# Reordering the shared `misc` PSUM bank in the second half: query transposes, router logits and score maxima, with the matching Vector and Scalar order

A Trainium2 kernel in raw Bass, reviewed for correctness before it was run.

## The reference

~~~python
import numpy as np
import jax
import jax.numpy as jnp
def _softmax(x, axis=-1):
    return jax.nn.softmax(x, axis=axis)
def _gelu(x):
    return jax.nn.gelu(x, approximate=True)
def _silu(x):
    return jax.nn.silu(x)
def _sigmoid(x):
    return jax.nn.sigmoid(x)
def _layernorm(x, axis=-1, eps=1e-05):
    m = jnp.mean(x, axis=axis, keepdims=True)
    v = jnp.var(x, axis=axis, keepdims=True)
    return (x - m) / jnp.sqrt(v + eps)
def _scatter_add(tgt, idx, src, axis=0):
    return tgt.at[idx].add(src)
def _segment_sum(src, seg, n):
    return jax.ops.segment_sum(src, seg, n)
kernel_name = 'mk_seq_preln_d1_jaxref_r8_f59ed2'
def setup_inputs(seed: int=0):
    np.random.seed(seed)
    _w = jnp.asarray
    def _L0_attn_setup():
        import jax, jax.numpy as jnp
        import numpy as np
        NUM_HEADS = 16
        def _stablemax3_s(x):
            pos = 1.0 + x * (1.0 + 0.5 * x * (1.0 + x / 3.0))
            neg = 1.0 / (1.0 - x * (1.0 - 0.5 * x * (1.0 - x / 3.0)))
            return jnp.where(x >= 0, pos, neg)
        def stablemax3(logits, axis=-1):
            logits = logits - jnp.max(logits, axis=axis, keepdims=True)
            s = _stablemax3_s(logits)
            return s / jnp.sum(s, axis=axis, keepdims=True)
        key = jax.random.key(seed)
        k1, k2, k3 = jax.random.split(key, 3)
        B, S, D = (2, 256, 128)
        x = jax.random.normal(k1, (B, S, D), dtype=jnp.float32)
        w_qkv = jax.random.normal(k2, (3 * D, D), dtype=jnp.float32) * 0.02
        w_out = jax.random.normal(k3, (D, D), dtype=jnp.float32) * 0.02
        b_out = jnp.zeros((D,), dtype=jnp.float32)
        return {'x': x, 'w_qkv': w_qkv, 'w_out': w_out, 'b_out': b_out}
    _L0_attn_in = _L0_attn_setup()
    def _L0_ffn_setup():
        import jax, jax.numpy as jnp
        import numpy as np
        B, S, D, F, E, K = (4, 256, 128, 512, 4, 2)
        key = jax.random.key(seed)
        k = jax.random.split(key, 6)
        x = jax.random.normal(k[0], (B, S, D), jnp.float32)
        router_w = jax.random.normal(k[1], (D, E), jnp.float32) * D ** (-0.5)
        router_b = jnp.zeros((E,), jnp.float32)
        w1 = jax.random.normal(k[2], (E, D, F), jnp.float32) * 0.02
        w3 = jax.random.normal(k[3], (E, D, F), jnp.float32) * 0.02
        w2 = jax.random.normal(k[4], (E, F, D), jnp.float32) * 0.02
        return {'x': x, 'router_w': router_w, 'router_b': router_b, 'w1': w1, 'w3': w3, 'w2': w2}
    _L0_ffn_in = _L0_ffn_setup()
    _d = {'L0_attn_x': _L0_attn_in['x'], 'L0_attn_w_qkv': _L0_attn_in['w_qkv'], 'L0_attn_w_out': _L0_attn_in['w_out'], 'L0_attn_b_out': _L0_attn_in['b_out'], 'L0_ffn_router_w': _L0_ffn_in['router_w'], 'L0_ffn_router_b': _L0_ffn_in['router_b'], 'L0_ffn_w1': _L0_ffn_in['w1'], 'L0_ffn_w3': _L0_ffn_in['w3'], 'L0_ffn_w2': _L0_ffn_in['w2']}
    _x0 = _d['L0_attn_x']
    _d['L0_attn_x'] = jax.random.normal(jax.random.fold_in(jax.random.key(seed), 1), (32, 256, 128), dtype=_x0.dtype)
    del _x0
    return _d
def reference(L0_attn_x, L0_attn_w_qkv, L0_attn_w_out, L0_attn_b_out, L0_ffn_router_w, L0_ffn_router_b, L0_ffn_w1, L0_ffn_w3, L0_ffn_w2):
    def _L0_attn_ref(x, w_qkv, w_out, b_out):
        import jax, jax.numpy as jnp
        import numpy as np
        NUM_HEADS = 16
        def _stablemax3_s(x):
            pos = 1.0 + x * (1.0 + 0.5 * x * (1.0 + x / 3.0))
            neg = 1.0 / (1.0 - x * (1.0 - 0.5 * x * (1.0 - x / 3.0)))
            return jnp.where(x >= 0, pos, neg)
        def stablemax3(logits, axis=-1):
            logits = logits - jnp.max(logits, axis=axis, keepdims=True)
            s = _stablemax3_s(logits)
            return s / jnp.sum(s, axis=axis, keepdims=True)
        B, S, D = x.shape
        H = NUM_HEADS
        hd = D // H
        scale = hd ** (-0.5)
        qkv = x @ w_qkv.T
        qkv = qkv.reshape(B, S, 3, H, hd)
        qkv = jnp.transpose(qkv, (2, 0, 3, 1, 4))
        q, k, v = (qkv[0], qkv[1], qkv[2])
        attn = jnp.einsum('bhsd,bhtd->bhst', q, k) * scale
        attn = stablemax3(attn, axis=-1)
        out = jnp.einsum('bhst,bhtd->bhsd', attn, v)
        out = jnp.transpose(out, (0, 2, 1, 3)).reshape(B, S, D)
        return out @ w_out.T + b_out
    def _L0_ffn_ref(x, router_w, router_b, w1, w3, w2):
        import jax, jax.numpy as jnp
        import numpy as np
        B, S, D, F, E, K = (4, 256, 128, 512, 4, 2)
        b, s, d = x.shape
        T = b * s
        e = router_w.shape[1]
        xf = x.reshape(T, d)
        logits = xf @ router_w + router_b
        probs = jax.nn.softmax(logits, axis=-1)
        top_p, top_i = jax.lax.top_k(probs, K)
        top_p = top_p / jnp.sum(top_p, axis=-1, keepdims=True)
        gates = jnp.zeros((T, e), xf.dtype).at[jnp.arange(T)[:, None], top_i].add(top_p)
        h = jax.nn.silu(jnp.einsum('td,edf->etf', xf, w1)) * jnp.einsum('td,edf->etf', xf, w3)
        expert_out = jnp.einsum('etf,efd->etd', h, w2)
        out = jnp.einsum('te,etd->td', gates, expert_out)
        return out.reshape(b, s, d)
    x = L0_attn_x
    x = x + _L0_attn_ref(_layernorm(x, axis=-1), L0_attn_w_qkv, L0_attn_w_out, L0_attn_b_out)
    x = x + _L0_ffn_ref(_layernorm(x, axis=-1), L0_ffn_router_w, L0_ffn_router_b, L0_ffn_w1, L0_ffn_w3, L0_ffn_w2)
    return x
_drawn_inputs = setup_inputs
def setup_inputs(seed=0):
    import zlib
    import numpy as np
    out = dict(_drawn_inputs(seed))
    spreads = {'L0_attn_b_out': (0.0, 0.1), 'L0_ffn_router_b': (0.0, 0.8)}
    factors = {'L0_attn_w_qkv': 8.0,
     'L0_attn_w_out': 8.0,
     'L0_ffn_router_w': 8.0,
     'L0_ffn_w1': 6.373,
     'L0_ffn_w3': 6.343,
     'L0_ffn_w2': 6.352}
    for name, (base, spread) in spreads.items():
        noise = np.random.default_rng([zlib.crc32(name.encode()), seed]).standard_normal(out[name].shape)
        drawn = base * np.exp(spread * noise) if base else spread * noise
        out[name] = jnp.asarray(drawn.astype(out[name].dtype))
    for name, factor in factors.items():
        out[name] = (out[name] * factor).astype(out[name].dtype)
    return out
~~~

## The kernel before

This version passed the check below.

Parts that the change does not touch are left out, as marked.

~~~python
import concourse.bass as bass
from concourse import mybir
from contextlib import ExitStack
def attention_then_experts_kernel(nc: bass.Bass, x: bass.AP, w_qkv: bass.AP, w_out: bass.AP, b_out: bass.AP,
                                  router_w: bass.AP, router_b: bass.AP, w1: bass.AP, w3: bass.AP, w2: bass.AP,
                                  out: bass.AP):
    F32 = mybir.dt.float32
    F32R = mybir.dt.float32r
    ALU = mybir.AluOpType
    ACT = mybir.ActivationFunctionType
    AX = mybir.AxisListType
    B, S, D = x.shape
    E, _, F = w1.shape
    H = 16
    HD = D // H
    SCALE = float(HD) ** -0.5
    EPS = 1e-5
    C = S // 128
    G = H // 4
    FB = F // 128
    NB = E * FB
    U = G * C
    HALF = 64
    MROW = 124
    STEP = HALF // HD
    GP = H // 2
    UP = NB // 2
    scratch = nc.dram_tensor("qk_scratch", [4, 128, S], F32).ap()
    gate_scratch = nc.dram_tensor("gate_scratch", [128, C * E], F32).ap()
# ... lines 30 to 32 left out
    with ctx:
        def sb(name, shape, dt=F32):
            return ctx.enter_context(nc.sbuf_tensor(name, shape, dt))
        def sem(name):
            return ctx.enter_context(nc.semaphore(name))
# ... lines 38 to 100 left out
        sc = ctx.enter_context(nc.psum_tensor("sc", [128, 2, 4 * S], F32))
        up = ctx.enter_context(nc.psum_tensor("up", [128, 2, 2 * S], F32))
        up_b, up_a = up[:, 0, :], up[:, 1, :]
        pv = ctx.enter_context(nc.psum_tensor("pv", [128, 2, S], F32))
        misc = ctx.enter_context(nc.psum_tensor("misc", [128, 512], F32))
# ... lines 106 to 181 left out
        STACKED = 16 * 12
        RANK = 2 + E.bit_length() - 1
        GATE = 4
# ... lines 185 to 209 left out
        def _(sp):
# ... lines 211 to 232 left out
            def first_half(i, off):
# ... lines 234 to 239 left out
                if has(i, off + 2):
                    after(sp, xn_ok, xn_used)
                    sp.dma_start(x_in[:], batch_at(x, x_from)).then_inc(x_loaded, 16)
                if isinstance(i, int) and n == -2:
                    other_weights()
                if has(i, off - 2):
# ... lines 246 to 249 left out
                if has(i, off + 1):
# ... lines 251 to 256 left out
                    sp.wait_ge(qk_stored, stored_qk)
                    if isinstance(i, int) and 0 <= n + 1 < 2:
                        sp.wait_ge(blank[par], 2)
                    for r, part in enumerate((0, 0, 2, 2)):
                        if isinstance(i, int) and n == -1:
                            continue
                        sp.dma_start(q_stack[par][r::STEP, :, :].bitcast(F32),
                                     scratch[part].rearrange("(g e) t -> e g t", g=GP)).then_inc(stacked[par], 16)
                    for r, part in enumerate((1, 3, 1, 3)):
                        of_head = scratch[part].rearrange("(g j d) t -> j d g t", g=GP, j=2)
                        for j in range(2):
                            sp.dma_start(k_pad[par][HALF * j + r:HALF * (j + 1):STEP, :, j, :].bitcast(F32),
                                         of_head[j]).then_inc(stacked[par], 16)
                    if isinstance(i, int) and 0 <= n + 1 < 2:
                        for j in range(2):
                            sp.dma_start(k_pad[par][MROW + 2 * j:MROW + 2 * j + 2, :, j, :].bitcast(F32),
# ... lines 273 to 276 left out
            def second_half(i, off):
# ... lines 278 to 281 left out
                if has(i, off + 1):
                    par = (off + 1) % 2
                    sp.wait_ge(m_ok, m_split_at)
                    sp.dma_start(q_stack[par][MROW:, :, :].bitcast(F32), m_split[:]).then_inc(m_stacked[par], 16)
                if has(i, off - 2):
# ... lines 287 to 298 left out
        def _(pool):
            nc.gpsimd.memset(ident[:], 0.0).then_inc(consts_ok, 1)
            nc.gpsimd.memset(earlier[:], 1.0).then_inc(consts_ok, 1)
            nc.gpsimd.memset(eps_all[:], EPS)
# ... lines 303 to 306 left out
            pool.wait_ge(consts_ok, 3)
            nc.gpsimd.affine_select(out=ident[:], in_=ident[:], compare_op=ALU.not_equal, fill=1.0, base=0,
                                    pattern=[[-1, 128]], channel_multiplier=1).then_inc(ident_ok, 1)
            nc.gpsimd.affine_select(out=earlier[:], in_=earlier[:], compare_op=ALU.is_ge, fill=0.0, base=-1,
# ... lines 311 to 319 left out
            def first_half(i, off):
                if has(i, off + 1):
# ... lines 322 to 327 left out
                    nc.gpsimd.tensor_tensor(qk_split[:, 1, :], qk[:], qk_split[:, 0, :].bitcast(F32),
                                            ALU.subtract).then_inc(qk_ok, 1)
                if isinstance(i, int) and no(i, off) == -1:
                    blank_stacks(pool, 1)
                if has(i, off - 2):
# ... lines 333 to 336 left out
            def second_half(i, off):
                lo, hi = (0 if has(i, off - 1) else C), (2 * C if has(i, off + 2) else C)
                if lo < hi:
                    n = no(i, off)
# ... lines 341 to 349 left out
                if lo < hi:
# ... lines 351 to 360 left out
                    if has(i, off + 2):
                        after(pool, xnT_full, n + 2)
                    nc.gpsimd.tensor_tensor(rstd[:, s], rstd0[:, s], newton[:, s], ALU.mult).then_inc(rstd_ok, 1)
                    nc.gpsimd.drain()
                    for t in range(lo, hi):
                        dst, src = ((xn2[:, t, :], y_acc[(off - 1) % 2][:, t, :]) if t < C
                                    else (xn[:, t - C, :], x_in[:, t - C, :]))
                        ins = nc.gpsimd.tensor_scalar(dst, src, mean_var[:, t, 0:1], rstd[:, t:t + 1], ALU.subtract,
                                                      ALU.mult)
                        if t == C - 1:
                            ins.then_inc(xn2_ok, 1)
                        if t == 2 * C - 1:
                            ins.then_inc(xn_ok, 1)
                if has(i, off - 1):
                    m = no(i, off) - 1
                    pool.wait_ge(xn2_out, m + 1)
                    after(pool, b_full, UP * m)
                    nc.gpsimd.tensor_tensor(xn2_hi[:], xn2_T[:], zero[:].to_broadcast([128, S]),
# ... lines 379 to 392 left out
                    while j:
                        pool.wait_ge(rank_step, RANK * m + step)
                        dst = above[:, :, :, 0:j] if j > 1 else rank[:].unsqueeze(3)
                        nc.gpsimd.tensor_tensor(dst, above[:, :, :, 0:j], above[:, :, :, j:2 * j],
                                                ALU.add).then_inc(rank_step, 1)
                        j, step = j // 2, step + 1
                if isinstance(i, int) and no(i, off) == 0:
                    pool.wait_ge(ld_bias, 16 * 3)
                if has(i, off):
# ... lines 402 to 409 left out
        def _(act):
            def first_half(i, off):
                n = no(i, off)
                act.preload_act_table_set("silu_and_others")
                def square(u):
# ... lines 415 to 417 left out
                    act.wait_ge(w_full, k + 1)
                    after(act, poly_ok, k - 1 if u > 1 else k - u)
                    nc.scalar.activation(w_sq[:, u % 2, :], sc[:, u % 2, :], ACT.Square).then_inc(sq_ok, 1)
                def silu(u):
# ... lines 422 to 424 left out
                    act.wait_ge(a_full, k + 1)
                    after(act, hid_ok, k - 1 if u > 1 else k - u)
                    nc.scalar.activation(silu_a[:, u % 2, :], up_a[:], ACT.Silu).then_inc(silu_ok, 1)
                silu(0)
                if isinstance(i, int) and n == -1:
                    act.wait_ge(qk_stored, 16)
                    act.wait_ge(blank[0], 2)
# ... lines 432 to 448 left out
                if has(i, off - 1):
                    m = n - 1
                    act.wait_ge(attnT_full, m + 1)
                    after(act, res_full, m)
                    nc.scalar.copy(attn_T[:], misc[:, 0:S]).then_inc(attnT_ok, 1)
                silu(5)
                square(6)
# ... lines 456 to 458 left out
            def second_half(i, off):
                n = no(i, off)
                act.preload_act_table_set("natural_log_exp_and_others")
                def log_of(g):
                    act.wait_ge(poly_ok, U * n + C * (g + 1))
                    nc.scalar.activation(poly[:, C * g:C * (g + 1), :], poly[:, C * g:C * (g + 1), :], ACT.Ln,
                                         bias=two[:]).then_inc(ln_ok, 1)
                def weights_of(g):
                    act.wait_ge(ln_ok, G * n + g + 1)
                    nc.scalar.activation(poly[:, C * g:C * (g + 1), :], poly[:, C * g:C * (g + 1), :], ACT.Exp,
                                         scale=-1.0).then_inc(p_ok, 1)
                if has(i, off):
                    log_of(0)
                lo, hi = (0 if has(i, off - 1) else C), (2 * C if has(i, off + 2) else C)
                if lo < hi:
                    k = n + 2
                    s = slice(lo, hi)
                    act.wait_ge(var_ok, k + 1)
                    nc.scalar.activation(ln_var[:, s], var_eps[:, s], ACT.Ln).then_inc(lnv_ok, 1)
                    act.wait_ge(lnv_ok, k + 1)
                    after(act, rstd_ok, k)
                    nc.scalar.activation(rstd0[:, s], ln_var[:, s], ACT.Exp, scale=-0.5).then_inc(rstd0_ok, 1)
                for g in range(G):
                    if has(i, off) and g < G - 1:
                        log_of(g + 1)
                    if has(i, off):
                        weights_of(g)
                    if g == G - 1 and has(i, off - 1):
                        m = n - 1
                        act.wait_ge(shift_ok, m + 1)
                        after(act, gates_ok, GATE * m)
                        nc.scalar.activation(exp_l[:], shifted[:], ACT.Exp).then_inc(exp_ok, 1)
            act.wait_ge(consts_v, 4)
            over_batches(act, first_half, second_half)
        @block.vector
        def _(dve):
            nc.vector.memset(two[:], 2.0).then_inc(consts_v, 1)
            for par in range(2):
                nc.vector.memset(v_pad[par][:], 0.0)
            nc.vector.memset(gates[0][:], 0.0).then_inc(consts_v, 1)
            dve.wait_ge(consts_v, 2)
            for par in range(2):
                nc.vector.memset(v_pad[par][:, :, :, 16 + HD], 1.0).then_inc(consts_v, 1)
            dve.wait_ge(wT_full, 1)
            by_part = misc[:].rearrange("p (s d) -> p s d", s=4)
            for part, factor in ((0, 1.0), (1, -SCALE), (2, 1.0), (3, 1.0)):
                nc.vector.tensor_scalar(proj_T[:, part, :], by_part[:, part, :], factor, None,
                                        ALU.mult).then_inc(proj_ok, 1)
            def split_weights(k, hi, lo, raw):
                nc.vector.tensor_copy(hi, raw).then_inc(split_ok, 1)
                dve.wait_ge(split_ok, 2 * k + 1)
                nc.vector.tensor_tensor(lo, raw, hi.bitcast(F32), ALU.subtract).then_inc(split_ok, 1)
            def split_w1():
                dve.wait_ge(ld_experts, 16 * 3)
                split_weights(0, w1_hi[:].rearrange("p e f -> p (e f)"), w1_lo[:].rearrange("p e f -> p (e f)"),
                              poly[:, 0:2, :].rearrange("p a n -> p (a n)"))
            def split_w3():
                split_weights(1, w3_hi[:].rearrange("p e f -> p (e f)"), w3_lo[:].rearrange("p e f -> p (e f)"),
                              poly[:, 2:4, :].rearrange("p a n -> p (a n)"))
            def first_half(i, off):
# ... lines 519 to 527 left out
                def polynomial(u):
# ... lines 529 to 532 left out
                    nc.vector.scalar_tensor_tensor(poly[:, u, :], w_sq[:, u % 2, :], 3.0, sc[:, u % 2, :],
                                                   ALU.add, ALU.mult).then_inc(poly_ok, 1)
                if isinstance(i, int) and n == -1:
                    dve.wait_ge(ld_bias, 16 * 3)
                if isinstance(i, int) and n == 0:
                    split_w3()
                def values_copied():
# ... lines 540 to 542 left out
                    nc.vector.tensor_copy(v_pad[par][:, :, :, 16:16 + HD],
                                          misc[:, 0:C * D].rearrange("p (c h d) -> p c h d", c=C, d=HD)).then_inc(v_ok, 1)
                def normalized():
                    m = n - 1
                    by_head = misc[:].rearrange("p (a j b e) -> p a j b e", a=C * G // 2, j=4, e=16)
                    dve.wait_ge(oq_full, m + 1)
                    nc.vector.reciprocal(den_r[:], misc[:].rearrange("p (h e) -> p h e", e=16)[:, :, HD]).then_inc(den_ok, 1)
                    dve.wait_ge(den_ok, m + 1)
                    after(dve, attnT_full, m)
# ... lines 552 to 558 left out
                def attention_added():
# ... lines 560 to 563 left out
                    for c in range(C):
                        nc.vector.tensor_tensor(y_acc[par][:, c, :], misc[:, c * D:(c + 1) * D],
                                                x_resb[:, c, :], ALU.add).then_inc(y_ok, 1)
                def input_statistics():
# ... lines 568 to 570 left out
                for u in range(U):
                    if u == 0 and has(i, off - 2):
                        hidden(0)
                    if u == 1 and has(i, off + 1):
                        values_copied()
                    if u == 3 and has(i, off + 2):
                        input_statistics()
                    if u == U - 1 and has(i, off - 1):
                        attention_added()
                    if has(i, off):
                        polynomial(u)
                    if u > 0 and has(i, off - 2):
                        hidden(u)
                    if u == 3 and has(i, off - 1):
                        normalized()
                if isinstance(i, int) and n == -1:
                    split_w1()
            def second_half(i, off):
                n = no(i, off)
                def router_T():
# ... lines 591 to 593 left out
                    after(dve, lg_full, m)
                    nc.vector.tensor_copy(xn2_T[:], misc[:, 0:S]).then_inc(xn2_out, 1)
                def statistics():
                    lo, hi = (0 if has(i, off - 1) else C), (2 * C if has(i, off + 2) else C)
                    k = n + 2
                    if lo < hi:
                        if has(i, off - 1):
                            dve.wait_ge(y_ok, C * n)
                        after(dve, xn_ok, min(n + 2, B) if isinstance(i, int) else n + 2)
                        after(dve, xn2_ok, n - 1)
                        for c in range(C if has(i, off - 1) else 0):
                            nc.vector.bn_stats(stats[:, c, :], y_acc[(off - 1) % 2][:, c, :])
                        nc.vector.drain()
                        for s in range(lo, hi):
                            last = nc.vector.bn_aggr(mean_var[:, s, :], stats[:, s, :])
                        last.then_inc(agg_ok, 1)
                def scores_max(u):
                    g, c = u // C, u % C
                    dve.wait_ge(s_full, U * (n + 1) + u + 1)
                    by_row = mx[:, c, :].rearrange("p (j a) -> p j a", j=2)
                    nc.vector.tensor_reduce(by_row[:, :, 2 * g:2 * g + 2],
                                            sc[:, u % 2, :].rearrange("p (j k t) -> p j k t", j=2, k=2), AX.X, ALU.min,
                                            negate=True).then_inc(s_used, 1)
                def queries_and_keys_copied():
                    m = n + 2
                    dve.wait_ge(qk_full, m + 1)
                    after(dve, qk_ok, m)
                    nc.vector.tensor_copy(qk[:], misc[:]).then_inc(qk_out, 1)
                def queries_T():
                    m = n + 2
                    dve.wait_ge(xnT_full, m + 1)
                    after(dve, v_full, m)
                    nc.vector.tensor_copy(xn_T[:], misc[:, 0:S]).then_inc(xnT_ok, 1)
                def experts_added():
                    m, par = n - 2, off % 2
                    dve.wait_ge(down_full, m + 1)
                    nc.vector.tensor_tensor(y_acc[par][:], up[:, :, 0:D], y_acc[par][:], ALU.add).then_inc(acc_ok, 1)
                def route_logits():
                    m = n - 1
                    dve.wait_ge(lg_full, m + 1)
                    after(dve, gates_ok, GATE * m)
                    for c in range(C):
                        last = nc.vector.tensor_tensor(logits[:, c, :], misc[:, c * E:(c + 1) * E], router_b_all[:],
                                                       ALU.add)
                    last.then_inc(lg_ok, 1)
                    dve.wait_ge(lg_ok, m + 1)
                    nc.vector.tensor_reduce(top_l[:], logits[:], AX.X, ALU.max).then_inc(top_ok, 1)
                    dve.wait_ge(top_ok, m + 1)
                    after(dve, exp_ok, m)
                    nc.vector.tensor_tensor(shifted[:], logits[:], top_l[:].unsqueeze(2).to_broadcast([128, C, E]),
                                            ALU.subtract).then_inc(shift_ok, 1)
                def split_maxima():
                    m = n + 1
                    rows = mx[:].rearrange("p c (j g) -> p c j g", j=2)
                    dve.wait_ge(s_used, U * (m + 1))
                    after(dve, mT_full, m)
                    nc.vector.tensor_scalar(mx_split[:, :, :, 0, :], rows, 1.0, None, ALU.add).then_inc(mx_hi_ok, 1)
                    dve.wait_ge(mx_hi_ok, m + 1)
                    nc.vector.scalar_tensor_tensor(mx_split[:, :, :, 1, :], rows, 1.0,
                                                   mx_split[:, :, :, 0, :].bitcast(F32), ALU.add,
                                                   ALU.subtract).then_inc(mx_ok, 1)
                def maxima_out():
                    m = n + 1
                    dve.wait_ge(mT_full, m + 1)
                    after(dve, m_stacked[off % 2], pair_count(i, off, 16))
                    nc.vector.tensor_copy(m_split[:], misc[0:2 * H, 0:S]).then_inc(m_ok, 1)
                def compare():
                    for c in range(C):
                        l_j = logits[:, c, :].unsqueeze(1).to_broadcast([128, E, E])
                        l_i = logits[:, c, :].unsqueeze(2).to_broadcast([128, E, E])
                        nc.vector.tensor_tensor(above[:, c], l_j, l_i, ALU.is_gt)
                        last = nc.vector.tensor_tensor(equal[:, c], l_j, l_i, ALU.is_equal)
                    last.then_inc(compared, 1)
                def gate_step(k):
                    m, par = n - 1, (off - 1) % 2
                    if k == 0:
                        dve.wait_ge(rank_step, RANK * (m + 1))
                        dve.wait_ge(exp_ok, m + 1)
                        op = nc.vector.scalar_tensor_tensor(chosen[:], rank[:], 1.5, exp_l[:], ALU.is_lt, ALU.mult)
                    if k == 1:
                        dve.wait_ge(gates_ok, GATE * m + 1)
                        op = nc.vector.tensor_reduce(chosen_sum[:], chosen[:], AX.X, ALU.add)
                    if k == 2:
                        dve.wait_ge(gates_ok, GATE * m + 2)
                        op = nc.vector.reciprocal(chosen_r[:], chosen_sum[:])
                    if k == 3:
                        dve.wait_ge(gates_ok, GATE * m + 3)
                        after(dve, gates_out, 16 * (m - 1))
                        op = nc.vector.tensor_tensor(gates[par][:], chosen[:],
                                                     chosen_r[:].unsqueeze(2).to_broadcast([128, C, E]), ALU.mult)
                    op.then_inc(gates_ok, 1)
                statistics()
                for u in range(U):
                    if u == 6 and has(i, off - 1):
                        router_T()
                    if has(i, off + 1):
                        scores_max(u)
                if has(i, off + 1):
                    split_maxima()
                if has(i, off - 2):
                    experts_added()
                if has(i, off + 1):
                    maxima_out()
                if has(i, off - 1):
                    route_logits()
                    compare()
                if has(i, off + 2):
                    queries_T()
                    queries_and_keys_copied()
                if has(i, off - 1):
                    for k in range(GATE):
                        gate_step(k)
            dve.wait_ge(consts_ok, 4)
            dve.wait_ge(consts_v, 4)
            over_batches(dve, first_half, second_half)
        @block.tensor
        def _(pe):
            pe.wait_ge(ident_ok, 1)
            pe.wait_ge(ld_proj, 16 * 2)
            for s in range(4):
                last = nc.tensor.transpose(misc[:, s * D:(s + 1) * D], poly[:, 4, s * D:(s + 1) * D], ident[:])
            last.then_inc(wT_full, 1)
            pe.wait_ge(proj_ok, 4)
            def exact(dst, lhs, rhs):
                terms = ((0, 0), (0, 1), (1, 0))
                for k, (a, b) in enumerate(terms):
                    last = nc.tensor.matmul(dst, lhs[a], rhs[b], start=(k == 0), stop=(k == len(terms) - 1))
                return last
            def weighted_values(i, off, g):
                n, par = no(i, off), off % 2
                pe.wait_ge(p_ok, G * n + g + 1)
                if g == 0:
                    pe.wait_ge(v_ok, n + 1)
                    after(pe, o_ok, n)
                    if has(i, off - 2):
                        pe.wait_ge(hid_ok, UP * (n - 1))
                first = 16 - 16 * (g % 2)
                for c in range(C):
                    for j in range(4):
                        at = (2 * (j % 2) + j // 2) * S
                        last = nc.tensor.matmul(pv[32 * j:32 * j + 32, g // 2, :],
                                                v_pad[par][:, c, 4 * g + j, first:first + 32],
                                                poly[:, C * g + c, at:at + S], start=(g % 2 == 0 and c == 0),
                                                stop=(g % 2 == 1 and c == C - 1))
                last.then_inc(pv_full, 1)
            def up(u, dst, hi, lo, full):
# ... lines 740 to 752 left out
            def up_b_unit(i, off, u):
                m = no(i, off)
                if u < 3:
                    after(pe, hid_ok, UP * m + u)
                elif u == 3:
                    pe.wait_ge(o_ok, min(m + 2, B) if isinstance(i, int) else m + 2)
                else:
                    pe.wait_ge(hid_ok, UP * m + u - 1)
                if u == 0:
                    after(pe, acc_ok, m)
                up(u, b_bank[u], w3_hi, w3_lo, b_full)
            def distances(i, off, u):
                m, par = no(i, off), off % 2
                g, c = u // C, u % C
                if u < 2:
                    pe.wait_ge(s_used, U * (m + 1) - 1 + u)
                else:
                    pe.wait_ge(poly_ok, U * m + u - 1)
                if u == 0:
                    pe.wait_ge(m_stacked[par], pair_count(i, off, 16))
                    if isinstance(i, int) and 0 <= m < 2:
                        pe.wait_ge(ones_in[par], 32)
                for k in range(2):
                    for j in range(2):
                        at = (2 * j + k) * S
                        last = nc.tensor.matmul(sc[:, u % 2, at:at + S],
                                                k_pad[par][:, 2 * g + k, j, c * 128:(c + 1) * 128],
                                                q_stack[par][:, 2 * g + k, :], start=True, stop=True)
                last.then_inc(w_full, 1)
            def first_half(i, off):
# ... lines 783 to 792 left out
                if has(i, off + 1):
                    m = n + 1
                    pe.wait_ge(qk_out, m + 1)
                    for c in range(C):
                        last = nc.tensor.matmul(misc[:, c * D:(c + 1) * D], xn_T[:, c * 128:(c + 1) * 128],
                                                proj_T[:, 2, :], start=True, stop=True)
                    last.then_inc(v_full, 1)
                if has(i, off - 1):
# ... lines 801 to 804 left out
                if has(i, off - 1):
                    m = n - 1
                    pe.wait_ge(o_ok, m + 1)
                    if has(i, off + 1):
                        pe.wait_ge(v_ok, n + 2)
                    else:
                        pe.wait_ge(lg_ok, m)
                        if has(i, off):
                            pe.wait_ge(m_ok, n + 1)
                    for c in range(C):
                        for a in range(G // 2):
                            at = (c * G // 2 + a) * 128
                            last = nc.tensor.transpose(misc[:, at:at + 128], o_T[:, a, c * 128:(c + 1) * 128], ident[:])
                    last.then_inc(oq_full, 1)
                distance(3)
# ... lines 820 to 823 left out
                if has(i, off - 1):
                    m = n - 1
                    pe.wait_ge(attn_ok, m + 1)
                    for c in range(C):
                        last = nc.tensor.transpose(misc[:, c * 128:(c + 1) * 128], attn[:, c, :], ident[:])
                    last.then_inc(attnT_full, 1)
                ups(5)
                distance(6)
                if has(i, off - 1):
                    m = n - 1
                    pe.wait_ge(attnT_ok, m + 1)
                    for c in range(C):
                        last = nc.tensor.matmul(misc[:, c * D:(c + 1) * D], attn_T[:, c * 128:(c + 1) * 128],
                                                proj_T[:, 3, :], start=True, stop=True)
                    last.then_inc(res_full, 1)
                ups(6)
                distance(7)
                ups(7)
            def second_half(i, off):
                n = no(i, off)
                if isinstance(i, int) and n == 0:
                    pe.wait_ge(split_ok, 4)
                    pe.wait_ge(ld_experts, 16 * 3)
                    pe.wait_ge(ld_bias, 16 * 3)
                def scores(u):
                    m, par = n + 1, (off + 1) % 2
                    g, c = u // C, u % C
                    if u < 2:
                        after(pe, poly_ok, U * m - 1 + u)
                        if u == 0:
                            pe.wait_ge(stacked[par], pair_count(i, off + 1, STACKED))
                    else:
                        pe.wait_ge(s_used, U * m + u - 1)
                    for k in range(2):
                        for j in range(2):
                            at, rows = (2 * j + k) * S, slice(HALF * j, HALF * j + 60)
                            last = nc.tensor.matmul(sc[:, u % 2, at:at + S],
                                                    q_stack[par][rows, 2 * g + k, c * 128:(c + 1) * 128],
                                                    k_pad[par][rows, 2 * g + k, j, :], start=True, stop=True)
                    last.then_inc(s_full, 1)
                def down(e, c):
                    if not has(i, off - 2):
                        return
                    m = n - 2
                    if e == 0:
                        if c == 0:
                            pe.wait_ge(hid_ok, UP * (m + 1) - 1)
                        else:
                            pe.wait_ge(silu_ok, UP * (m + 1))
                    pe.wait_ge(gated, UP * m + FB // 2 * (e + 1))
                    for f in range(FB):
                        last = nc.tensor.matmul((up_b, up_a)[c][:, 0:D], hid[:, FB * e + f, c * 128:(c + 1) * 128],
                                                w2_sb[:, FB * e + f, :], start=(e == 0 and f == 0),
                                                stop=(e == E - 1 and f == FB - 1))
                    if e == E - 1 and c == C - 1:
                        last.then_inc(down_full, 1)
                def score(u):
                    if has(i, off + 1):
                        scores(u)
                def maxima_T():
                    pe.wait_ge(mx_ok, n + 2)
                    if has(i, off - 1):
                        pe.wait_ge(xn2_out, n)
                    else:
                        pe.wait_ge(v_ok, n + 2)
                    for c in range(C):
                        last = nc.tensor.transpose(misc[0:2 * H, c * 128:(c + 1) * 128],
                                                   mx_split[:, c].rearrange("p j h g -> p (j h g)").bitcast(F32), ident[:])
                    last.then_inc(mT_full, 1)
                def queries_operand():
                    m = n + 2
                    pe.wait_ge(xn_ok, m + 1)
                    if has(i, off - 1):
                        pe.wait_ge(lg_ok, n)
                    elif has(i, off + 1):
                        pe.wait_ge(m_ok, n + 2)
                    for c in range(C):
                        last = nc.tensor.transpose(misc[:, c * 128:(c + 1) * 128], xn[:, c, :], ident[:])
                    last.then_inc(xnT_full, 1)
                def queries_and_keys():
                    m = n + 2
                    pe.wait_ge(xnT_ok, m + 1)
                    nc.tensor.matmul(misc[:, 0:S], proj_T[:, 0, :], xn_T[:], start=True, stop=True)
                    nc.tensor.matmul(misc[:, S:2 * S], proj_T[:, 1, :], xn_T[:], start=True,
                                     stop=True).then_inc(qk_full, 1)
                def router_operand():
                    m = n - 1
                    pe.wait_ge(xn2_ok, m + 1)
                    pe.wait_ge(y_ok, C * (m + 1))
                    for c in range(C):
                        last = nc.tensor.transpose(misc[:, c * 128:(c + 1) * 128], xn2[:, c, :], ident[:])
                    last.then_inc(xn2T_full, 1)
                def router_logits():
                    m = n - 1
                    pe.wait_ge(xn2_out, m + 1)
                    if has(i, off + 1):
                        pe.wait_ge(m_ok, n + 2)
                    for c in range(C):
                        cs = slice(c * 128, (c + 1) * 128)
                        last = nc.tensor.matmul(misc[:, c * E:(c + 1) * E], xn2_T[:, cs], rw[:], start=True, stop=True)
                    last.then_inc(lg_full, 1)
                down(0, 0)
                score(0)
                score(1)
                down(0, 1)
                down(1, 0)
                score(2)
                score(3)
                down(1, 1)
                down(2, 0)
                score(4)
                score(5)
                down(2, 1)
                if has(i, off - 1):
                    router_operand()
                down(3, 0)
                score(6)
                score(7)
                down(3, 1)
                if has(i, off):
                    weighted_values(i, off, 0)
                    weighted_values(i, off, 1)
                if has(i, off + 1):
                    maxima_T()
                if has(i, off - 1):
                    up_a_unit(i, off - 1, 0)
                    router_logits()
                    up_b_unit(i, off - 1, 0)
                if has(i, off + 2):
                    queries_operand()
                if has(i, off):
                    weighted_values(i, off, 2)
                if has(i, off + 2):
                    queries_and_keys()
            over_batches(pe, first_half, second_half)
_INS = ['L0_attn_x', 'L0_attn_w_qkv', 'L0_attn_w_out', 'L0_attn_b_out', 'L0_ffn_router_w', 'L0_ffn_router_b',
        'L0_ffn_w1', 'L0_ffn_w3', 'L0_ffn_w2']
_OUTS = [((32, 256, 128), 'float32')]
def kernel(**inputs):
    import numpy as _np
    import concourse.bacc as _bacc
    from concourse import mybir as _mybir
    from concourse.bass_utils import run_bass_kernel_spmd as _run
    nc = _bacc.Bacc("TRN2", target_bir_lowering=False, num_devices=1)
    arrays, args = {}, []
    for name in _INS:
        a = _np.ascontiguousarray(inputs[name])
        arrays[f"in_{name}_dram"] = a
        args.append(nc.dram_tensor(f"in_{name}_dram", a.shape, _mybir.dt.from_np(a.dtype), kind="ExternalInput").ap())
    for i, (shape, dtype) in enumerate(_OUTS):
        dt = _mybir.dt.from_np(_np.dtype(dtype))
        args.append(nc.dram_tensor(f"out_{i}_dram", shape, dt, kind="ExternalOutput").ap())
    attention_then_experts_kernel(nc, *args)
    r = _run(nc, [arrays], core_ids=[0])
    got = tuple(r.results[0][f"out_{i}_dram"] for i in range(len(_OUTS)))
    return got[0]
~~~

## The change

The change starts the router and query work earlier in each second half. The query transposes move into the upper half of `misc`, right behind the router transposes. The router logits follow the last score block, and the maxima and the query/key products come after. On VectorE, `route_logits` is split into `biased_logits` and `shifted_logits` so that reads of `misc` fill gaps between `scores_max` units. On ScalarE the gate exponential runs before the last block of attention weights, so the gate chain finishes sooner.

~~~diff
--- before.py
+++ after.py
@@ -480,15 +480,15 @@
                     nc.scalar.activation(rstd0[:, s], ln_var[:, s], ACT.Exp, scale=-0.5).then_inc(rstd0_ok, 1)
                 for g in range(G):
                     if has(i, off) and g < G - 1:
                         log_of(g + 1)
-                    if has(i, off):
-                        weights_of(g)
                     if g == G - 1 and has(i, off - 1):
                         m = n - 1
                         act.wait_ge(shift_ok, m + 1)
                         after(act, gates_ok, GATE * m)
                         nc.scalar.activation(exp_l[:], shifted[:], ACT.Exp).then_inc(exp_ok, 1)
+                    if has(i, off):
+                        weights_of(g)
             act.wait_ge(consts_v, 4)
             over_batches(act, first_half, second_half)
         @block.vector
         def _(dve):
@@ -622,21 +622,23 @@
                 def queries_T():
                     m = n + 2
                     dve.wait_ge(xnT_full, m + 1)
                     after(dve, v_full, m)
-                    nc.vector.tensor_copy(xn_T[:], misc[:, 0:S]).then_inc(xnT_ok, 1)
+                    nc.vector.tensor_copy(xn_T[:], misc[:, S:2 * S]).then_inc(xnT_ok, 1)
                 def experts_added():
                     m, par = n - 2, off % 2
                     dve.wait_ge(down_full, m + 1)
                     nc.vector.tensor_tensor(y_acc[par][:], up[:, :, 0:D], y_acc[par][:], ALU.add).then_inc(acc_ok, 1)
-                def route_logits():
+                def biased_logits():
                     m = n - 1
                     dve.wait_ge(lg_full, m + 1)
                     after(dve, gates_ok, GATE * m)
                     for c in range(C):
                         last = nc.vector.tensor_tensor(logits[:, c, :], misc[:, c * E:(c + 1) * E], router_b_all[:],
                                                        ALU.add)
                     last.then_inc(lg_ok, 1)
+                def shifted_logits():
+                    m = n - 1
                     dve.wait_ge(lg_ok, m + 1)
                     nc.vector.tensor_reduce(top_l[:], logits[:], AX.X, ALU.max).then_inc(top_ok, 1)
                     dve.wait_ge(top_ok, m + 1)
                     after(dve, exp_ok, m)
@@ -685,21 +687,25 @@
                 statistics()
                 for u in range(U):
                     if u == 6 and has(i, off - 1):
                         router_T()
+                    if u == 6 and has(i, off + 2):
+                        queries_T()
+                    if u == 7 and has(i, off - 1):
+                        biased_logits()
                     if has(i, off + 1):
                         scores_max(u)
                 if has(i, off + 1):
                     split_maxima()
                 if has(i, off - 2):
                     experts_added()
+                if has(i, off - 1):
+                    shifted_logits()
                 if has(i, off + 1):
                     maxima_out()
                 if has(i, off - 1):
-                    route_logits()
                     compare()
                 if has(i, off + 2):
-                    queries_T()
                     queries_and_keys_copied()
                 if has(i, off - 1):
                     for k in range(GATE):
                         gate_step(k)
@@ -879,50 +885,50 @@
                         last.then_inc(down_full, 1)
                 def score(u):
                     if has(i, off + 1):
                         scores(u)
-                def maxima_T():
-                    pe.wait_ge(mx_ok, n + 2)
-                    if has(i, off - 1):
-                        pe.wait_ge(xn2_out, n)
-                    else:
-                        pe.wait_ge(v_ok, n + 2)
-                    for c in range(C):
-                        last = nc.tensor.transpose(misc[0:2 * H, c * 128:(c + 1) * 128],
-                                                   mx_split[:, c].rearrange("p j h g -> p (j h g)").bitcast(F32), ident[:])
-                    last.then_inc(mT_full, 1)
-                def queries_operand():
-                    m = n + 2
-                    pe.wait_ge(xn_ok, m + 1)
-                    if has(i, off - 1):
-                        pe.wait_ge(lg_ok, n)
-                    elif has(i, off + 1):
-                        pe.wait_ge(m_ok, n + 2)
-                    for c in range(C):
-                        last = nc.tensor.transpose(misc[:, c * 128:(c + 1) * 128], xn[:, c, :], ident[:])
-                    last.then_inc(xnT_full, 1)
-                def queries_and_keys():
-                    m = n + 2
-                    pe.wait_ge(xnT_ok, m + 1)
-                    nc.tensor.matmul(misc[:, 0:S], proj_T[:, 0, :], xn_T[:], start=True, stop=True)
-                    nc.tensor.matmul(misc[:, S:2 * S], proj_T[:, 1, :], xn_T[:], start=True,
-                                     stop=True).then_inc(qk_full, 1)
                 def router_operand():
                     m = n - 1
                     pe.wait_ge(xn2_ok, m + 1)
                     pe.wait_ge(y_ok, C * (m + 1))
                     for c in range(C):
                         last = nc.tensor.transpose(misc[:, c * 128:(c + 1) * 128], xn2[:, c, :], ident[:])
                     last.then_inc(xn2T_full, 1)
+                def queries_operand():
+                    m = n + 2
+                    pe.wait_ge(xn_ok, m + 1)
+                    if m > 0 if isinstance(i, int) else True:
+                        pe.wait_ge(v_ok, m)
+                    for c in range(C):
+                        last = nc.tensor.transpose(misc[:, S + c * 128:S + (c + 1) * 128], xn[:, c, :], ident[:])
+                    last.then_inc(xnT_full, 1)
                 def router_logits():
                     m = n - 1
                     pe.wait_ge(xn2_out, m + 1)
-                    if has(i, off + 1):
-                        pe.wait_ge(m_ok, n + 2)
+                    if has(i, off + 2):
+                        pe.wait_ge(xnT_ok, n + 3)
                     for c in range(C):
                         cs = slice(c * 128, (c + 1) * 128)
                         last = nc.tensor.matmul(misc[:, c * E:(c + 1) * E], xn2_T[:, cs], rw[:], start=True, stop=True)
                     last.then_inc(lg_full, 1)
+                def maxima_T():
+                    pe.wait_ge(mx_ok, n + 2)
+                    if has(i, off - 1):
+                        pe.wait_ge(lg_ok, n)
+                    elif has(i, off + 2):
+                        pe.wait_ge(xnT_ok, n + 3)
+                    for c in range(C):
+                        last = nc.tensor.transpose(misc[0:2 * H, c * 128:(c + 1) * 128],
+                                                   mx_split[:, c].rearrange("p j h g -> p (j h g)").bitcast(F32), ident[:])
+                    last.then_inc(mT_full, 1)
+                def queries_and_keys():
+                    m = n + 2
+                    pe.wait_ge(xnT_ok, m + 1)
+                    if has(i, off + 1):
+                        pe.wait_ge(m_ok, n + 2)
+                    nc.tensor.matmul(misc[:, 0:S], proj_T[:, 0, :], xn_T[:], start=True, stop=True)
+                    nc.tensor.matmul(misc[:, S:2 * S], proj_T[:, 1, :], xn_T[:], start=True,
+                                     stop=True).then_inc(qk_full, 1)
                 down(0, 0)
                 score(0)
                 score(1)
                 down(0, 1)
@@ -935,27 +941,29 @@
                 score(5)
                 down(2, 1)
                 if has(i, off - 1):
                     router_operand()
+                if has(i, off + 2):
+                    queries_operand()
                 down(3, 0)
                 score(6)
                 score(7)
+                if has(i, off - 1):
+                    router_logits()
                 down(3, 1)
                 if has(i, off):
                     weighted_values(i, off, 0)
                     weighted_values(i, off, 1)
                 if has(i, off + 1):
                     maxima_T()
                 if has(i, off - 1):
                     up_a_unit(i, off - 1, 0)
-                    router_logits()
+                if has(i, off + 2):
+                    queries_and_keys()
+                if has(i, off - 1):
                     up_b_unit(i, off - 1, 0)
-                if has(i, off + 2):
-                    queries_operand()
                 if has(i, off):
                     weighted_values(i, off, 2)
-                if has(i, off + 2):
-                    queries_and_keys()
             over_batches(pe, first_half, second_half)
 _INS = ['L0_attn_x', 'L0_attn_w_qkv', 'L0_attn_w_out', 'L0_attn_b_out', 'L0_ffn_router_w', 'L0_ffn_router_b',
         'L0_ffn_w1', 'L0_ffn_w3', 'L0_ffn_w2']
 _OUTS = [((32, 256, 128), 'float32')]
~~~

## The check

The check is the build for the chip, then a run in the instruction-level simulator with its race detector on. The run must end, and the outputs must be finite and agree with the reference within bounds. The ways it can end:

A. it passes
B. a data race: two accesses to the same memory (SBUF, PSUM or DRAM) that nothing orders, a PSUM bank conflict among them
C. a semaphore race: a wait that different increments can meet, or an increment or clear that is not ordered with a wait and can change what the wait sees
D. deadlock or hang: instructions wait on each other for ever, whether the build finds the cycle, the simulator stops, or the run times out
E. NaN or inf turns up in an output or on the way
F. wrong values: finite, but they differ from the reference by more than the check allows
G. a read of memory that was never written or still holds another tile's data, or an access out of bounds
H. the build refuses the kernel: no space, an operand or instruction that the hardware rules do not allow, or a check of the builder such as low-precision accumulation
I. the chip stops the program with an error

## The review, before the run

`misc` is `[128, 512]` F32, which is 2 KiB per partition: exactly one PSUM bank. Ordering must therefore hold for the whole bank, not only for equal columns. The Trainium skill page "PSUM — Partial Sum Buffer" says a TensorE write and a VectorE read in one bank and quadrant collide even at disjoint columns.

**New order on `misc` in second half n**
- PE: `router_operand` (0:256), `queries_operand` (256:512), `router_logits` (0:8), `maxima_T` (rows 0:32, 0:256), `queries_and_keys` (0:512).
- DVE: `router_T`, `queries_T`, `biased_logits`, `maxima_out`, `queries_and_keys_copied`.

**Handovers that hold**
- `attention_added` to `router_operand`: `pe.wait_ge(y_ok, C * (m + 1))`.
- `values_copied` to `queries_operand`: `pe.wait_ge(v_ok, m)` with m = n+2 covers batch n+1. At n = -2 the earlier `proj_ok` wait covers it.
- Both copies to `router_logits`: `xn2_out >= n` and `xnT_ok >= n+3`.
- `biased_logits` to `maxima_T`: `lg_ok >= n`. For n = -1 and 0 the `xnT_ok` branch applies, and `v_ok` was already waited on.
- `maxima_out` to `queries_and_keys`: `m_ok >= n+2`.
- `queries_and_keys_copied` to the next values product: `qk_out`.
- Tail: n = B-1 waits for `lg_ok >= B-2` and `m_ok >= B`; n = B waits for `lg_ok >= B-1`. Both suffice.

**The handover that does not hold**
- `router_operand` increments `xn2T_full`, and DVE may then run `nc.vector.tensor_copy(xn2_T[:], misc[:, 0:S])`.
- PE goes straight on to `queries_operand`, which waits only for `xn_ok` and `v_ok`. It then writes `misc[:, S + c * 128:S + (c + 1) * 128]` in the same bank and on all 128 partitions.
- Nothing makes PE wait for `xn2_out >= n` before this write. The first such wait is in `router_logits`, later.
- On the other side, `router_T` is unchanged. Three of its lines are not shown, but it cannot have waited for this trip's `xnT_full`: in the old order `queries_operand` came after `lg_ok`, so that would have deadlocked.
- Pool signals `xn_ok` only C = 2 `tensor_scalar` operations after `xn2_ok`, with no DVE copy in between. `xn_ok` therefore does not order the pair.
- The first exposed trip is n = 1, the first with both `has(i, off - 1)` and `has(i, off + 2)`. It recurs through n = B-3.
- The columns are disjoint, so values would look right. The fault is a bank conflict.
- The new `xnT_ok` wait in `router_logits` guards the same kind of disjoint-column pair, so the bank rule is applied there and missing here.
- In steady state PE may finish the transposes while DVE is still in `scores_max(5)`. That timing is luck and gives no ordering.

**Deadlock**
- `biased_logits` before `scores_max(7)` needs `lg_full`. `router_logits` follows `score(7)`, which needs only maxima 0 to 5, so there is no cycle.
- `shifted_logits` follows `experts_added`; `down(3, 1)` precedes the weighted values on PE.
- ScalarE waits for `shift_ok` before `weights_of(3)`. PE's second half uses only groups 0 to 2, so nothing before `shift_ok` needs group 3.
- `maxima_T` needs `mx_ok` and `lg_ok`, and both are produced without it.

**SBUF reuse**
- `xn_T` is overwritten after `v_full >= n+2`, and the older query/key products precede that on PE.
- `logits`, `shifted` and `exp_l` keep their `gates_ok` and `exp_ok` guards. The `lg_ok` wait moved with `shifted_logits`.

**Counts, shapes, numerics**
- One increment per batch on `xnT_ok`, `lg_ok`, `m_ok` and `v_ok`, matching the waits.
- `misc[:, S:2 * S]` is in bounds and written before it is read.
- Every write to `misc` in this half is a transpose or a `start=True, stop=True` matmul, so no partial sum is lost. The arithmetic is unchanged.

Least trusted place: `queries_operand` against `router_T`. The remaining doubt is whether the detector judges PSUM by bank or only by bytes.

A 26%, B 65%, C 1%, D 3%, E 1%, F 2%, G 1%, H 1%, I 0%

Forecast: B

## The result

The version failed with a data race.

~~~text
PsumBankConflict: PSUM bank conflict (core 0): DVE READ(misc) and the earlier PE WRITE(misc) both use PSUM bank 7, partitions 0-31, and nothing orders them: the earlier instruction is PE instruction #222 and engine DVE is only synchronized with PE instructions through #220. Two engines may not access one 2048-byte PSUM bank within the same 32-partition quadrant at the same time, reads included and whether or not their bytes overlap (here partitions 0-127 on PE and 0-127 on DVE): the bank is one single-ported RAM per partition and the hardware does not arbitrate. On trn2 the NEFF runs to completion and NRT reports TRAINIUM_NC_ERROR_TYPE_PSUM_COLLISION (NRT_EXEC_COMPLETED_WITH_ERR, code 1004), a colliding read can return corrupted data and a colliding Activation or DVE write is mostly dropped; measured for every pairing of a PE write, an Activation read or write and a DVE read or write in one block, clean across quadrants and across banks. Order the two with a semaphore wait, or put them on different banks. (neuron-cc's scheduler fences such pairs, in a pass concourse does not run; Tile serializes the accesses to each PSUM bank.)
Prior Instruction I-3307 :  PE Matmult out=[dt.float32@misc_set+384:[[512, 128], [1, 128]]] in=[dt.float32@ident_set:[[128, 128], [1, 128]], dt.float32@xn_set+128:[[256, 128], [1, 128]]] start_tensor_calc=True stop_tensor_calc=True is_transpose=True tile_size=(128, 128) tile_position=(0, 0)  update:S[xnT_full]++1
Current Instruction I-1975 : DVE TensorCopy wait:S[xn2T_full]>=1 out=[dt.float32@xn2_T_set:[[256, 128], [1, 256]]] in=[dt.float32@misc_set:[[512, 128], [1, 256]]]  update:S[xn2_out]++1
~~~

## The repair

A later version passed the same check. Against the failing version:

~~~diff
--- before.py
+++ after.py
@@ -584,18 +584,20 @@
                     if u == 3 and has(i, off - 1):
                         normalized()
                 if isinstance(i, int) and n == -1:
                     split_w1()
             def second_half(i, off):
                 n = no(i, off)
                 def router_T():
                     m = n - 1
                     dve.wait_ge(xn2T_full, m + 1)
+                    if has(i, off + 2):
+                        dve.wait_ge(xnT_full, n + 3)
                     after(dve, xn2_lo_ok, m)
                     after(dve, lg_full, m)
                     nc.vector.tensor_copy(xn2_T[:], misc[:, 0:S]).then_inc(xn2_out, 1)
                 def statistics():
                     lo, hi = (0 if has(i, off - 1) else C), (2 * C if has(i, off + 2) else C)
                     k = n + 2
                     if lo < hi:
                         if has(i, off - 1):
                             dve.wait_ge(y_ok, C * n)
@@ -890,20 +892,19 @@
                     m = n - 1
                     pe.wait_ge(xn2_ok, m + 1)
                     pe.wait_ge(y_ok, C * (m + 1))
                     for c in range(C):
                         last = nc.tensor.transpose(misc[:, c * 128:(c + 1) * 128], xn2[:, c, :], ident[:])
                     last.then_inc(xn2T_full, 1)
                 def queries_operand():
                     m = n + 2
                     pe.wait_ge(xn_ok, m + 1)
-                    if m > 0 if isinstance(i, int) else True:
-                        pe.wait_ge(v_ok, m)
+                    after(pe, v_ok, m)
                     for c in range(C):
                         last = nc.tensor.transpose(misc[:, S + c * 128:S + (c + 1) * 128], xn[:, c, :], ident[:])
                     last.then_inc(xnT_full, 1)
                 def router_logits():
                     m = n - 1
                     pe.wait_ge(xn2_out, m + 1)
                     if has(i, off + 2):
                         pe.wait_ge(xnT_ok, n + 3)
                     for c in range(C):
~~~

## Which parts matter

Each of these was run through the same check:

- only the part of the repair at lines 593 to 593 (from `after(dve, xn2_lo_ok, m)`) of the failing version: passed the check
- only the part of the repair at lines 899 to 900 (from `if m > 0 if isinstance(i, int) else True:`) of the failing version: failed with a data race, as before

## Why

`misc` is one PSUM bank: 512 fp32 columns make 2,048 bytes per partition. Allocated after `sc` (four banks), `up` (two) and `pv` (one), it would be bank 7, the bank the tool names.

**What the change took away.** Before it, `queries_operand` wrote `misc` only after `pe.wait_ge(lg_ok, n)` whenever `has(i, off - 1)` held. VectorE raises `lg_ok` after `router_T` in its own order, so the copy was finished by then. The change moved the transposes to the upper half of `misc`, right behind `router_operand`, and replaced that wait by `pe.wait_ge(v_ok, m)`. VectorE raises that count in the preceding first half, before `router_T`, so it says nothing about this trip's copy.

**The order of events.**
1. PE runs the two transposes of `router_operand`; the last raises `xn2T_full`.
2. PE passes the `xn_ok` and `v_ok` waits and writes `misc[:, S + c * 128:S + (c + 1) * 128]`. For c = 1 the offset is 256 + 128 = 384, the tool's `misc_set+384`. That instruction raises `xnT_full`.
3. VectorE runs `router_T` after `dve.wait_ge(xn2T_full, m + 1)` and reads `misc[:, 0:S]`.

The printed wait is `S[xn2T_full]>=1`, so m = 0 and n = 1, the first trip with both a router and a query operand.

VectorE is synchronized "only" through PE instruction #220, and the write is #222. That fits #220 as the last router transpose and #221 and #222 as the two query transposes. `router_T` also waits on `xn2_lo_ok` and `lg_full`, both for an earlier batch. The wait on this trip's `xnT_full` stands in `queries_T`, one copy too late. The columns 0:256 and 256:512 are disjoint, but the rule goes by bank and quadrant.

**The repair.** The two added lines in `router_T` are `if has(i, off + 2):` and `dve.wait_ge(xnT_full, n + 3)`. The transposes belong to batch n + 2 and raise the count once per batch, so n + 3 means that this trip's have finished. The copy now follows both pairs of transposes.

PE's next write to `misc` is `router_logits`, which already waits for `xn2_out` and `xnT_ok`, so the other side is closed too. This is a real ordering and cures the fault. Run alone, it passed.

No cycle arises. `queries_operand` needs `xn_ok`, fed by `statistics()`, and `v_ok`. VectorE does its part of both before `router_T`.

The other part rewrites the guarded `v_ok` wait as `after(pe, v_ok, m)`. Run alone it failed with the same data race, and the repair passes without it, so it has nothing to do with the fault.

**Not settled.** A wait on `xn2_out` in `queries_operand` before its writes should also order the pair; not run. The report shows a missing order, not that the two accesses overlap in time. What the repair costs in time is not shown.

## On a chip

Yes, whenever the two accesses overlap in time. The Trainium skill page "PSUM — Partial Sum Buffer" reports that a TensorE write against a VectorE read in one bank and quadrant raised `PSUM_COLLISION` (status 1004), disjoint columns included, and that colliding reads mostly return wrong data, so `xn2_T` could be corrupted. Whether this kernel's timing would make them overlap is not shown.

## The review in hindsight

The review was right in letter, pair of instructions and first trip. The deciding step was to size `misc` as "exactly one PSUM bank" and then to ask, for each neighbouring pair of users, for a wait that covers the whole bank. That exposed "Nothing makes PE wait for `xn2_out >= n` before this write."

It also closed the tempting exits. `xn_ok` comes two Pool operations after `xn2_ok` with no copy between. The lines of `router_T` that it could not see could not hold a wait on this trip's `xnT_full`, since the old order would then have deadlocked. The repair's context lines confirm that.

Its remaining doubt was "whether the detector judges PSUM by bank or only by bytes". The tool's text answers it: by bank and quadrant, "whether or not their bytes overlap".

## What to carry to other kernels

When work moves into another part of a PSUM tensor so that it can start earlier, list the users of the whole 2 KiB bank in their new order and find a wait for every handover between two engines. Disjoint columns do not count as separate. If a wait is replaced, check that the new count is raised after the last access it must cover, not in an earlier phase. A consumer's wait protects only instructions behind it, so an earlier read on the same engine in the same bank needs that wait, or another ordering with the same writer, too.
